# A change to a kernel

A Trainium2 kernel in raw Bass. Each change is traced through the code before it is run; then its result is given, and at the end why.

## The inputs

From the reference program:

~~~python
kernel_name = 'mk_xattn_ffn_d2_seqx_r8_a4a175'
~~~

The reference program's inputs, by name, type and shape:

~~~text
x: float32 [64, 64, 128]
ctx_1024: float32 [64, 64, 128]
fside_BxSxS2_0: float32 [64, 64, 64]
mask_BxSxS2_ik1: int32 [64, 64, 64]
L0_xattn_ln_m_g: float32 [128]
L0_xattn_ln_m_b: float32 [128]
L0_xattn_ln_l_g: float32 [128]
L0_xattn_ln_l_b: float32 [128]
L0_xattn_Wq: float32 [128, 1024]
L0_xattn_Wkv: float32 [128, 2048]
L0_xattn_Wout: float32 [1024, 128]
L0_ffn_choice_w: float32 [8, 128]
L0_ffn_w1: float32 [8, 128, 256]
L0_ffn_w2: float32 [8, 256, 128]
L1_xattn_wq_k: float32 [128, 128]
L1_xattn_wq_b: float32 [128]
L1_xattn_wk_k: float32 [128, 128]
L1_xattn_wk_b: float32 [128]
L1_xattn_wv_k: float32 [128, 128]
L1_xattn_wv_b: float32 [128]
L1_xattn_wo_k: float32 [128, 128]
L1_xattn_wo_b: float32 [128]
L1_ffn_Wr: float32 [128, 16]
L1_ffn_Wg: float32 [16, 128, 64]
L1_ffn_Wu: float32 [16, 128, 64]
L1_ffn_Wd: float32 [16, 64, 128]
L1_ffn_Sg: float32 [128, 128]
L1_ffn_Su: float32 [128, 128]
L1_ffn_Sd: float32 [128, 128]
~~~

## The kernel

This version passes the check below. Parts that the changes do not touch are left out, as marked.

~~~python
from contextlib import ExitStack
import concourse.bass as bass
from concourse import mybir
F32 = mybir.dt.float32
FR = mybir.dt.float32r
I32 = mybir.dt.int32
U32 = mybir.dt.uint32
ALU = mybir.AluOpType
ACT = mybir.ActivationFunctionType
AX = mybir.AxisListType.X
P = 128
EPS = 1e-5
class Clock:
    def __init__(self, eng, step=1, keys=()):
        self.eng, self.step, self.keys, self.regs = eng, step, dict(keys), {}
    def enter(self, u):
        self.u, self.regs = u, {}
        for mul, add in ((per * self.step, add) for per, adds in self.keys.items() for add in adds):
# ... lines 19 to 21 left out
    def ge(self, sem, per, tile, k, alone=False):
        u, c = tile
        if u is None:
            if per * c + k > 0:
                self.eng.wait_ge(sem, per * c + k)
            return
        key = (per * self.step, per * c + k)
        self.eng.wait_ge(sem, self.regs[key])
        if alone:
            self.eng.nop(nofuse=True)
def at(tile, d):
    return (tile[0], tile[1] + d)
def live(tile, lo, hi):
    return tile[0] is not None or lo <= tile[1] < hi
# ... lines 36 to 40 left out
def fold_weights(nc, A, resid, kvraw, ident, wts):
    D, INNER = A["wq"].shape
    DH = 64
    H = INNER // DH
    NB, S, _ = A["x"].shape
    with ExitStack() as ctx:
# ... lines 47 to 67 left out
        def _(sp):
# ... lines 69 to 71 left out
            kv = kvraw[:].rearrange("p (b d) -> p b d", d=D)
            sp.dma_start(kv[0:S], A["ctx"].rearrange("b s d -> s b d")).then_inc(s_in, 16)
            sp.dma_start(kv[S:2 * S], A["x"].rearrange("b s d -> s b d")).then_inc(s_in, 16)
# ... lines 75 to 132 left out
def perceiver(nc, A, resid, kvraw, ident, wts):
    D, S, H = P, 64, 16
    NT = A["x"].shape[0] // 2
    with ExitStack() as ctx:
# ... lines 137 to 154 left out
        rz = [sb(f"exp_rsum{i}", [P, 4]) for i in range(2)]
# ... lines 156 to 162 left out
        sbank, tbank, ubank = ([pb(f"{n}{i}") for i in range(2)] for n in ("ps_s", "ps_t", "ps_u"))
# ... lines 164 to 173 left out
        s_s = sem("s_s")
        s_mx = sem("s_mx")
        s_e = sem("s_e")
        s_rz = sem("s_rz")
# ... lines 178 to 185 left out
        def chunk(i, j):
            return at(i, j // 4), j % 4
# ... lines 188 to 193 left out
        def on(tile):
# ... lines 195 to 207 left out
        def _(pe):
            c = Clock(pe, 2, KEYS["perceiver", "PE"])
            def body(i):
                for j in range(4):
                    tt, kt = chunk(i, j - 2)
                    if on(tt):
# ... lines 214 to 218 left out
                    if on(i):
# ... lines 220 to 223 left out
                        for k in range(4):
                            h = 8 * g + 2 * k
                            out = sbank[j % 2][:, k * P:(k + 1) * P]
                            mm = nc.tensor.matmul(out, q[r][:, b, h:h + 2, :], kvT[r][:, b, :], start=True, stop=True)
                        mm.then_inc(s_s, 1)
                    tu, ku = chunk(i, j - 3)
                    if on(tu):
# ... lines 231 to 239 left out
                    tq = at(i, 1)
                    if on(tq):
# ... lines 242 to 250 left out
                    ty = at(i, -2)
                    if j < 2 and on(ty):
# ... lines 253 to 264 left out
                    tk = at(i, 2)
                    if j == 2 and on(tk):
# ... lines 267 to 273 left out
        def _(act):
            c = Clock(act, 2, KEYS["perceiver", "ACT"])
            def body(i):
                for j in range(4):
                    tk = at(i, 2)
                    if j == 3 and on(tk):
                        c.ge(s_kvt, 1, tk, 1)
                        c.ge(s_s, 4, tk, -4)
# ... lines 282 to 284 left out
                    if on(tt):
# ... lines 286 to 288 left out
                    if on(i):
                        c.ge(s_mx, 4, i, j + 1)
                        c.ge(s_pn, 4, i, j - 1)
                        for k in range(4):
                            e = nc.scalar.activation(pe_[j % 2][:, k, :], sbank[j % 2][:, k * P:(k + 1) * P], ACT.Exp,
# ... lines 294 to 297 left out
                    if on(tu):
# ... lines 299 to 306 left out
        def _(dve):
            c = Clock(dve, 2, KEYS["perceiver", "DVE"])
            def body(i):
                for j in range(4):
                    if on(i):
                        c.ge(s_s, 4, i, j + 1)
                        c.ge(s_e, 4, i, j - 1)
                        nc.vector.tensor_reduce(nmax[j % 2][:], sbank[j % 2][:].rearrange("p (a b) -> p a b", a=4),
                                                AX, ALU.min).then_inc(s_mx, 1)
                    tk = at(i, 2)
                    tr, kr = chunk(i, j - 1)
                    if on(tr):
                        c.ge(s_e, 4, tr, kr + 1)
                        c.ge(s_pn, 4, tr, kr - 1)
                        nc.vector.reciprocal(rz[kr % 2][:], zsum[kr % 2][:]).then_inc(s_rz, 1)
                    tt, kt = chunk(i, j - 2)
                    if on(tt):
# ... lines 324 to 326 left out
                    tq = at(i, 1)
                    if on(tq):
# ... lines 329 to 331 left out
                    ty = at(i, -2)
                    if j == 2 and on(ty):
# ... lines 334 to 336 left out
                    tl = at(i, 3)
                    if on(tl) and j == 0:
# ... lines 339 to 345 left out
                    if on(tl) and j == 2:
# ... lines 347 to 351 left out
                        for b in range(2):
                            nc.vector.tensor_scalar(kn[:, b, :], raw[:, b, :], mv[:, b, 0:1], rstd[:, b:b + 1],
                                                    ALU.subtract, ALU.mult).then_inc(s_ln, 1)
# ... lines 355 to 360 left out
                    if on(tl) and j == 3:
                        c.ge(s_ln, 12, tl, 10)
                        c.ge(s_rs, 4, tl, 4)
                        for b in range(2):
                            nc.vector.tensor_scalar(kn[S:P, b, :], kn[S:P, b, :], mv[S:P, b, 0:1], rstd[S:P, b:b + 1],
                                                    ALU.subtract, ALU.mult).then_inc(s_ln, 1)
            schedule(c, body)
        @block.gpsimd
        def _(pool):
# ... lines 370 to 372 left out
            def body(i):
                for j in range(4):
                    tn, kn_ = chunk(i, j - 1)
                    if on(tn):
                        c.ge(s_rz, 4, tn, kn_ + 1)
                        c.ge(s_t, 4, tn, kn_ - 1)
                        nc.gpsimd.tensor_tensor(pn[kn_ % 2][:], pe_[kn_ % 2][:],
                                                rz[kn_ % 2][:].unsqueeze(2).to_broadcast((P, 4, P)),
                                                ALU.mult).then_inc(s_pn, 1)
                    tl = at(i, 3)
                    if on(tl) and j == 0:
# ... lines 384 to 387 left out
                    if on(tl) and j == 2:
# ... lines 389 to 392 left out
                    tk = at(i, 2)
                    if on(tk) and j == 0:
                        c.ge(s_ln, 12, tk, 12)
                        nc.gpsimd.tensor_tensor(kg[:], kn[:], wts["gain"][:].unsqueeze(1).to_broadcast((P, 2, D)),
                                                ALU.mult).then_inc(s_kv, 1)
# ... lines 398 to 400 left out
                        nc.gpsimd.tensor_tensor(kvf[:, tk[1] % 2], kg[:], wts["shift"][:].unsqueeze(1).to_broadcast((P, 2, D)),
                                                ALU.add).then_inc(s_kv, 1)
                    tq = at(i, 1)
                    if j == 3 and on(tq):
# ... lines 405 to 412 left out
def norm_and_score(nc, tag, resid, ident, score_src, E, z, logits, split=None, after=None):
    D = P
    NG = resid.shape[1] // (4 * D)
    with ExitStack() as ctx:
# ... lines 417 to 458 left out
        def _(dve):
# ... lines 460 to 466 left out
            def lo(g):
# ... lines 468 to 471 left out
            for g in range(NG):
# ... lines 473 to 475 left out
                for k in range(4):
                    nc.vector.tensor_scalar(z3[:, 4 * g + k, :], x3[:, 4 * g + k, :], mv[g % 2][:, k, 0:1],
                                            rstd[g % 2][:, k:k + 1], ALU.subtract, ALU.mult).then_inc(s_ln, 1)
                if split and g >= 1:
                    lo(g - 1)
            if split:
                lo(NG - 1)
# ... lines 483 to 522 left out
def softmax_rows(nc, tag, logits, E, NTL):
    with ExitStack() as ctx:
# ... lines 525 to 532 left out
        def _(dve):
            nc.vector.tensor_reduce(mx[:], lg, AX, ALU.max).then_inc(s_v, 1)
            dve.wait_ge(s_v, 1)
            nc.vector.tensor_tensor(lg, lg, mx[:].unsqueeze(2).to_broadcast((P, NTL, E)), ALU.subtract).then_inc(s_v, 1)
# ... lines 537 to 541 left out
            nc.vector.tensor_tensor(lg, lg, rs[:].unsqueeze(2).to_broadcast((P, NTL, E)), ALU.mult).then_inc(s_v, 1)
# ... lines 543 to 546 left out
def choose_tokens(nc, tag, ident, probs, cw):
    S, K = 64, 16
    with ExitStack() as ctx:
# ... lines 550 to 553 left out
        pT = sb("pT", [P, 4, S])
# ... lines 555 to 558 left out
        s_ptc = sem("s_ptc")
# ... lines 560 to 572 left out
        def _(act):
            act.wait_ge(s_pt, 1)
            nc.scalar.activation(pT[:], tb[0][:, 0:2 * P].rearrange("p (c s) -> p c s", c=4), ACT.Copy).then_inc(s_ptc, 1)
# ... lines 576 to 578 left out
        def _(dve):
            dve.wait_ge(s_ptc, 1)
            src = pT
# ... lines 582 to 591 left out
            nc.vector.tensor_tensor(w[0][:], w[1][:], pT[:], ALU.mult).then_inc(s_v, 1)
def choose_experts(nc, tag, ident, probs, cw):
    E, K = 16, 2
    NT = probs.shape[1] // E
    with ExitStack() as ctx:
# ... lines 597 to 602 left out
        def _(dve):
# ... lines 604 to 613 left out
            nc.vector.tensor_tensor(cw[:].rearrange("p (t e) -> p t e", e=E), left[:], pr, ALU.mult)
def transpose_weights(nc, tag, ident, cw, E, parts):
    NG = parts[0].shape[1] // 512
    hi, lo = parts
    with ExitStack() as ctx:
# ... lines 619 to 638 left out
        def _(dve):
            for g in range(NG):
                dve.wait_ge(s_h, g + 1)
                cols = slice(g * 512, (g + 1) * 512)
                nc.vector.tensor_tensor(lo[:, cols], tb[g % 2][0:E, :], hi[:, cols].bitcast(F32),
                                        ALU.subtract).then_inc(s_l, 1)
def experts(nc, tag, resid, ident, zT, cwT, E, up_src, down_src, shared):
    D, NG = P, zT[0].shape[1] // 512
# ... lines 647 to 653 left out
    with ExitStack() as ctx:
# ... lines 655 to 663 left out
        with ExitStack() as c2:
# ... lines 665 to 685 left out
            def _(dve):
                for n, (r, (hi, lo)) in enumerate(zip(raw, ups + [down])):
                    dve.wait_ge(s_hi, n + 1)
                    nc.vector.tensor_tensor(lo[:], r[:], hi[:].bitcast(F32), ALU.subtract)
# ... lines 690 to 721 left out
        def norm(tile, s):
            return at(tile, s // SU), s % SU
        def on(tile):
# ... lines 725 to 736 left out
        def _(pe):
            c = Clock(pe, 1, {SU: range(-8, SU + 3), G: range(-3, G + 2)})
            def body(i):
                for s in range(SU):
                    if on(i):
# ... lines 742 to 759 left out
                    if on(td):
# ... lines 761 to 770 left out
                    if on(ty) and ky % steps == steps - 1:
# ... lines 772 to 777 left out
                    if not on(i) and i[1] == NU and s >= AFTER:
# ... lines 779 to 781 left out
        def _(act):
            c = Clock(act, 1, {SU: range(-8, SU + 3), G: range(-3, G + 2)})
            def body(i):
                for s in range(SU):
                    if on(i):
# ... lines 787 to 790 left out
                    if on(th):
# ... lines 792 to 795 left out
                    if on(ty) and ky % steps == steps - 1:
# ... lines 797 to 801 left out
        def _(dve):
            c = Clock(dve, 1, {SU: range(-8, SU + 3), G: range(-3, G + 2)})
            def body(i):
                for s in range(SU):
                    if on(i):
# ... lines 807 to 812 left out
                        if gated:
                            mm = nc.vector.tensor_tensor(first[:], ub[r][:], act_out[r][:], ALU.mult)
# ... lines 815 to 817 left out
                        if weighted:
                            src = prod[r] if gated else act_out[r]
                            mm = nc.vector.tensor_tensor(hid[r][:], cb[r][:], src[:], ALU.mult)
                        mm.then_inc(s_hd, 1)
                    ty, ky = norm(i, s - AFTER)
                    if on(ty) and ky % steps == steps - 1:
# ... lines 824 to 830 left out
        def _(pool):
            c = Clock(pool, 1, {SU: range(-8, SU + 3)})
            def body(i):
                for s in range(SU):
                    th, kh = norm(i, s - 1)
                    if on(th):
# ... lines 837 to 840 left out
def mixture(nc, A, tag, resid, ident, score_src, E, choose, up_src, down_src, shared):
    NT = resid.shape[1] // P
    with ExitStack() as ctx:
        def sb(name, shape, dt=F32):
            return ctx.enter_context(nc.sbuf_tensor(tag + name, shape, dt))
        zT = [sb(f"zT_{n}", [P, NT * P], FR) for n in ("hi", "lo")]
        cwT = [sb(f"cwT_{n}", [E, NT * P], FR) for n in ("hi", "lo")]
# ... lines 848 to 858 left out
def attention_constants(nc, A, ident, K):
    H, S = 16, 64
    DH = P // H
    with ExitStack() as ctx:
# ... lines 863 to 876 left out
        def _(sp):
            with nc.allow_non_contiguous_dma(reason="one bias a partition"):
                sp.dma_start(bq[:], A["aq_b"].unsqueeze(1)).then_inc(s_small, 16)
                sp.dma_start(bk[:], A["ak_b"].unsqueeze(1)).then_inc(s_small, 16)
# ... lines 881 to 893 left out
        def _(dve):
# ... lines 895 to 901 left out
            for j in range(2):
                nc.vector.tensor_scalar(K["wo"][:, j, :], wo[:], K["jj"][:, j:j + 1], None, ALU.mult)
            nc.vector.tensor_scalar(K["sq"][:], K["jj"][:], float(DH) ** -0.5, None, ALU.mult).then_inc(s_v, 1)
            dve.wait_ge(s_v, 5)
            nc.vector.tensor_scalar(K["bq"][:], K["sq"][:], bq[:], None, ALU.mult)
            nc.vector.tensor_scalar(K["bk"][:], K["jp"][:], bk[:], None, ALU.mult)
            for r in range(2):
                nc.vector.memset(K[f"vb{r}"][:], 0.0)
            dve.wait_ge(s_mask, 2 * 16)
            nc.vector.tensor_scalar(K["neg"][:], mask[:], -1.0, 1e9, ALU.add, ALU.mult)
def attention(nc, A, resid, ident, K):
    D, S, H = P, 64, 16
    NQ = resid.shape[1] // (2 * D)
    with ExitStack() as ctx:
# ... lines 916 to 921 left out
        st, mv = sb("ln_stats", [P, 2, 6]), sb("ln_meanvar", [P, 2, 2])
        ve, rstd, mhalf = sb("ln_vareps", [P, 2]), sb("ln_rstd", [P, 2]), sb("minus_half", [P, 2])
        z = sb("z", [P, 2, D])
        cstage = sb("ctx_tiles", [P, 2, D])
        zT = sb("zT", [P, 256])
        ctxT = sb("ctxT", [P, 4, 2, S])
        qx = [sb(f"qx{i}", [P, 4, 2, S]) for i in range(2)]
        kx = [sb(f"kx{i}", [P, 4, 2, S]) for i in range(2)]
        vb = [K["vb0"], K["vb1"]]
        sm = [sb(f"scores{i}", [P, 4, 2, S]) for i in range(2)]
        mx = [sb(f"max{i}", [P, 4, 2]) for i in range(2)]
        ex = [sb(f"exp{i}", [P, 4, 2, S]) for i in range(2)]
        pg = [sb(f"probs{i}", [P, 4, 2, S]) for i in range(2)]
        pT = [sb(f"probsT{i}", [P, 512]) for i in range(2)]
        zs = [sb(f"exp_sum{i}", [P, 4, 4, 2]) for i in range(2)]
        rz = sb("exp_rsum", [P, 32])
        on = sb("out_normed", [P, 4, D])
        oT = sb("outT", [P, 2, 4, S])
        sbank, tbank = ([pb(f"{n}{i}") for i in range(2)] for n in ("ps_s", "ps_t"))
        obank, prep, qkbank, ybank = pb("ps_o"), pb("ps_prep"), pb("ps_qk"), pb("ps_y")
        s_half = sem("s_half")
        s_ln = sem("s_ln")
        s_rs = sem("s_rs")
        s_bo = sem("s_bo")
        s_cs = sem("s_cs")
        s_zt = sem("s_zt")
        s_ztc = sem("s_ztc")
        s_qk = sem("s_qk")
        s_qx = sem("s_qx")
        s_v = sem("s_v")
        s_vb = sem("s_vb")
        s_s = sem("s_s")
        s_ma = sem("s_ma")
        s_mx = sem("s_mx")
        s_sub = sem("s_sub")
        s_e = sem("s_e")
        s_sum = sem("s_sum")
        s_gp = sem("s_gp")
        s_t = sem("s_t")
        s_ptc = sem("s_ptc")
        s_pv = sem("s_pv")
        s_rz = sem("s_rz")
        s_on = sem("s_on")
        s_ot = sem("s_ot")
        s_otc = sem("s_otc")
        s_y = sem("s_y")
        s_x = sem("s_x")
        def step(i, j):
            return at(i, j // 4), j % 4
        def quad_cols(q, width):
            u, c = q
            return slice(c * width, (c + 1) * width) if u is None else bass.ds(u * (2 * width) + c * width, width)
        def quad_batches(q):
            u, c = q
            return slice(4 * c, 4 * c + 4) if u is None else bass.ds(u * 8 + 4 * c, 4)
        def ctx_tiles(q):
            u, c = q
            return slice(2 * c, 2 * c + 2) if u is None else bass.ds(u * 4 + 2 * c, 2)
        def on_(q):
            return live(q, 0, NQ)
        def schedule(clock, body):
            for i in range(-2, 4):
                body((None, i))
            with clock.eng.Fori(2, NQ // 2 - 1) as u:
                clock.enter(u)
                body((u, 0))
                body((u, 1))
                clock.leave()
            for i in range(NQ - 2, NQ + 2):
                body((None, i))
        block = ctx.enter_context(nc.Block())
        @block.tensor
        def _(pe):
            c = Clock(pe, 2, KEYS["attention", "PE"])
            def body(i):
                for j in range(4):
                    tt, kt = step(i, j - 2)
                    if on_(tt):
                        c.ge(s_gp, 4, tt, kt + 1)
                        c.ge(s_ptc, 4, tt, kt - 1)
# ... lines 1002 to 1017 stand in the diff
                        c.ge(s_vb, 2, ti, 0)
                        c.ge(s_cs, 1, ti, 1)
                        for t in range(2):
                            nc.tensor.transpose(prep[:, t * P:(t + 1) * P], z[:, t], ident[:])
                        for t in range(2):
                            mm = nc.tensor.transpose(prep[:, (2 + t) * P:(3 + t) * P], cstage[:, t], ident[:])
                        mm.then_inc(s_zt, 1)
                    if j == 1 and on_(ti):
                        c.ge(s_ztc, 1, ti, 1)
                        c.ge(s_qx, 4, ti, 0)
                        nc.tensor.matmul(qkbank[:, 0:256], K["wq"][:], zT[:], start=True, stop=True)
                        nc.tensor.matmul(qkbank[:, 256:512], K["wk"][:], ctxT[:, :, 0, :], start=True, stop=True).then_inc(s_qk, 1)
                    if j == 2 and on_(ti):
# ... lines 1031 to 1047 stand in the diff
                        c.ge(s_x, 1, ty, 0)
                        for b in range(4):
                            mm = nc.tensor.transpose(ybank[:, b * P:(b + 1) * P], on[:, b], ident[:])
                        mm.then_inc(s_ot, 1)
                    if j == 1 and on_(ty):
                        c.ge(s_otc, 1, ty, 1)
                        for t in range(2):
                            for jj in range(2):
                                mm = nc.tensor.matmul(ybank[:, t * P:(t + 1) * P], oT[:, jj, 2 * t:2 * t + 2, :],
                                                      K["wo"][:, jj, :], start=(jj == 0), stop=(jj == 1))
                        mm.then_inc(s_y, 1)
            schedule(c, body)
        @block.scalar
        def _(act):
            c = Clock(act, 2, KEYS["attention", "ACT"])
            def body(i):
                for j in range(4):
                    tt, kt = step(i, j - 2)
                    if on_(tt):
                        c.ge(s_t, 4, tt, kt + 1)
                        c.ge(s_pv, 4, tt, kt - 1)
                        nc.scalar.activation(pT[kt % 2][:], tbank[kt % 2][:], ACT.Copy).then_inc(s_ptc, 1)
                    ti = at(i, 1)
                    if j == 0 and on_(ti):
                        c.ge(s_zt, 1, ti, 1)
                        c.ge(s_v, 1, ti, 0)
                        nc.scalar.activation(zT[:], prep[:, 0:256], ACT.Copy)
                        nc.scalar.activation(ctxT[:], prep[:, 256:512].rearrange("p (b s) -> p b s", b=4).unsqueeze(2)
                                             .to_broadcast((P, 4, 2, S)), ACT.Copy).then_inc(s_ztc, 1)
                    tc = at(i, 2)
                    if j == 3 and on_(tc):
                        c.ge(s_zt, 1, tc, 0)
                        nc.scalar.activation(cstage[:], K["ctx"][:, ctx_tiles(tc), :], ACT.Copy).then_inc(s_cs, 1)
                    if j == 1 and on_(ti):
                        c.ge(s_qk, 1, ti, 1)
                        r = ti[1] % 2
                        for k in range(2):
                            for dst, off, scale, bias in ((qx, 0, "sq", "bq"), (kx, 256, "jp", "bk")):
                                nc.scalar.activation(dst[r][:, :, k, :],
                                                     qkbank[:, off:off + 256].rearrange("p (b s) -> p b s", b=4),
                                                     ACT.Identity, bias=K[bias][:, k:k + 1],
                                                     scale=K[scale][:, k:k + 1]).then_inc(s_qx, 1)
                    ty = at(i, -2)
                    if j == 0 and on_(ty):
                        c.ge(s_ot, 1, ty, 1)
                        c.ge(s_y, 1, ty, 0)
                        nc.scalar.activation(oT[:], ybank[:].rearrange("p (b j s) -> p j b s", b=4, j=2),
                                             ACT.Copy).then_inc(s_otc, 1)
                    if on_(i):
                        c.ge(s_sub, 4, i, j + 1)
                        c.ge(s_gp, 4, i, j - 1)
                        c.ge(s_sum, 4, i, j - 1)
                        nc.scalar.activation(ex[j % 2][:], sm[j % 2][:], ACT.Exp).then_inc(s_e, 1)
            schedule(c, body)
        @block.vector
        def _(dve):
            c = Clock(dve, 2, KEYS["attention", "DVE"])
            def body(i):
                for j in range(4):
                    if on_(i):
                        c.ge(s_s, 4, i, j + 1)
                        c.ge(s_e, 4, i, j - 1)
                        neg = K["neg"][:, quad_batches(i), :].unsqueeze(2).to_broadcast((P, 4, 2, S))
                        nc.vector.tensor_tensor(sm[j % 2][:], sbank[j % 2][:].rearrange("p (b j s) -> p b j s", b=4, j=2),
                                                neg, ALU.add).then_inc(s_ma, 1)
                        c.ge(s_ma, 4, i, j + 1)
                        nc.vector.tensor_reduce(mx[j % 2][:], sm[j % 2][:], AX, ALU.max).then_inc(s_mx, 1)
                    ts, ks = step(i, j - 1)
                    if on_(ts):
                        c.ge(s_e, 4, ts, ks + 1)
                        nc.vector.tensor_reduce(zs[ts[1] % 2][:, :, ks, :], ex[ks % 2][:], AX, ALU.add).then_inc(s_sum, 1)
                    tp = at(i, -1)
                    if j == 1 and on_(tp):
                        c.ge(s_sum, 4, tp, 4)
                        nc.vector.reciprocal(rz[:], zs[tp[1] % 2][:].rearrange("p b r j -> p (b r j)")).then_inc(s_rz, 1)
                    if j == 3 and on_(tp):
                        c.ge(s_pv, 4, tp, 4)
                        c.ge(s_rz, 1, tp, 1)
                        c.ge(s_ot, 1, tp, 0)
                        nc.vector.tensor_tensor(on[:].rearrange("p b (g e) -> p (b g) e", e=16),
                                                obank[:].rearrange("p (g e) -> p g e", e=16),
                                                rz[:].unsqueeze(2).to_broadcast((P, 32, 16)), ALU.mult).then_inc(s_on, 1)
                    ti = at(i, 1)
                    if j == 3 and on_(ti):
                        c.ge(s_v, 1, ti, 1)
                        if live(tp, 0, NQ):
                            c.ge(s_pv, 4, tp, 4)
                        for jp in range(2):
                            rows = slice(jp * S, (jp + 1) * S)
                            src = prep[rows, :].rearrange("p (b r j e) -> p b r j e", b=4, r=4, j=2)[:, :, :, jp, :]
                            dst = vb[ti[1] % 2][rows].rearrange("p b (r j e) -> p b r j e", r=4, j=2)[:, :, :, jp, :]
                            bias = K["bv"][rows].rearrange("p (r j e) -> p r j e", r=4, j=2)[:, :, jp, :]
                            nc.vector.tensor_tensor(dst, src, bias.unsqueeze(1).to_broadcast((S, 4, 4, 16)),
                                                    ALU.add).then_inc(s_vb, 1)
                    ty = at(i, -2)
                    if j == 2 and on_(ty):
                        c.ge(s_y, 1, ty, 1)
                        c.ge(s_bo, 1, ty, 1)
                        cols = quad_cols(ty, 2 * D)
                        nc.vector.tensor_tensor(resid[:, cols], ybank[:, 0:256], resid[:, cols], ALU.add).then_inc(s_x, 1)
                    tl = at(i, 2)
                    if on_(tl) and j in (0, 2):
                        x = resid[:, quad_cols(tl, 2 * D)].rearrange("p (t d) -> p t d", t=2)
                        if j == 0:
                            for t in range(2):
                                nc.vector.bn_stats(st[:, t, :], x[:, t, :]).then_inc(s_ln, 1)
                            c.ge(s_ln, 6, tl, 2, alone=True)
                            for t in range(2):
                                nc.vector.bn_aggr(mv[:, t, :], st[:, t, :]).then_inc(s_ln, 1)
                        else:
                            c.ge(s_rs, 2, tl, 2)
                            c.ge(s_zt, 1, tl, 0)
                            for t in range(2):
                                nc.vector.tensor_scalar(z[:, t, :], x[:, t, :], mv[:, t, 0:1], rstd[:, t:t + 1],
                                                        ALU.subtract, ALU.mult).then_inc(s_ln, 1)
            schedule(c, body)
        @block.gpsimd
        def _(pool):
            c = Clock(pool, 2, KEYS["attention", "Pool"])
            nc.gpsimd.memset(mhalf[:], -0.5).then_inc(s_half, 1)
            pool.wait_ge(s_half, 1)
            def body(i):
                for j in range(4):
                    ts, ks = step(i, j - 1)
                    if on_(ts):
                        c.ge(s_e, 4, ts, ks + 1)
                        c.ge(s_t, 4, ts, ks - 1, alone=True)
                        gp = K["gp"][:, quad_batches(ts), :].unsqueeze(2).to_broadcast((P, 4, 2, S))
                        nc.gpsimd.tensor_tensor(pg[ks % 2][:], ex[ks % 2][:], gp, ALU.mult).then_inc(s_gp, 1)
                    if on_(i):
                        c.ge(s_mx, 4, i, j + 1)
                        nc.gpsimd.tensor_tensor(sm[j % 2][:], sm[j % 2][:],
                                                mx[j % 2][:].unsqueeze(3).to_broadcast((P, 4, 2, S)),
                                                ALU.subtract).then_inc(s_sub, 1)
                    tl = at(i, 2)
                    if on_(tl) and j == 1:
                        c.ge(s_ln, 6, tl, 4, alone=True)
                        nc.gpsimd.tensor_scalar(ve[:], mv[:, :, 1], EPS, None, ALU.add).then_inc(s_rs, 1)
                        c.ge(s_rs, 2, tl, 1)
                        nc.gpsimd.tensor_tensor(rstd[:], ve[:], mhalf[:], ALU.pow).then_inc(s_rs, 1)
                    if on_(tl) and j == 3:
                        c.ge(s_ln, 6, tl, 6, alone=True)
                        x = resid[:, quad_cols(tl, 2 * D)].rearrange("p (t d) -> p t d", t=2)
                        nc.gpsimd.tensor_tensor(x, x, K["bo"][:].unsqueeze(1).to_broadcast((P, 2, D)),
                                                ALU.add).then_inc(s_bo, 1)
            schedule(c, body)
def second_attention(nc, A, resid, ident):
    with ExitStack() as ctx:
        shapes = {"gp": [P, 64, 64], "neg": [P, 64, 64], "ctx": [P, 32, P], "wq": [P, P], "wk": [P, P], "wv": [P, P],
                  "bv": [P, P], "bo": [P, P], "jj": [P, 2], "jp": [P, 2], "sq": [P, 2], "bq": [P, 2], "bk": [P, 2],
                  "wo": [P, 2, P], "vb0": [P, 4, P], "vb1": [P, 4, P]}
        K = {k: ctx.enter_context(nc.sbuf_tensor("attn_" + k, s, F32)) for k, s in shapes.items()}
        attention_constants(nc, A, ident, K)
        attention(nc, A, resid, ident, K)
KEYS = {
    ("attention", "PE"): {1: range(-2, 4), 2: (2, 4), 4: (-3, -2, -1, 0, 1, 2, 3, 4, 5, 6, 8), 6: (12, 18)},
    ("attention", "ACT"): {1: range(-2, 4), 4: range(-3, 9)},
    ("attention", "DVE"): {1: range(-1, 4), 2: (6, 8), 4: range(-1, 9), 6: (14, 20)},
    ("attention", "Pool"): {2: (5, 7), 4: range(-2, 9), 6: (16, 18, 22, 24)},
    ("perceiver", "PE"): {1: range(-2, 4), 2: (0, 2, 4, 6, 8), 4: range(-4, 12)},
    ("perceiver", "ACT"): {1: (-2, -1, 0, 3, 4), 2: (4, 6), 4: range(-3, 13)},
    ("perceiver", "DVE"): {1: (-1, 0, 2, 3, 4), 2: (6, 8), 4: (*range(-2, 13), 14, 16, 18, 20),
                           12: (38, 40, 42, 44, 46, 50, 52, 54, 56, 58)},
    ("perceiver", "Pool"): {1: (1, 2), 2: range(2, 8), 4: (*range(-2, 8), 13, 15, 17, 19),
                            12: (36, 40, 46, 48, 52, 58)},
# ... lines 1213 to 1265 left out
~~~

## The check

Each version is built for the chip and then run in the instruction-level simulator with its race detector on. The run must end, and the outputs must be finite and agree with the reference within bounds. A version can fail by a data race, a semaphore race, a deadlock, NaN or inf, wrong values, a read of memory that it has not written, or a refusal by the build. The simulator fills memory that was never written with NaN and refuses most reads of bytes that still belong to an earlier tile.

## Change 1, to the kernel above

~~~diff
--- before.py
+++ after.py
@@ -1002,16 +1002,30 @@
                         for b in range(4):
                             mm = nc.tensor.transpose(tbank[kt % 2][:, b * P:(b + 1) * P], pg[kt % 2][:, b], ident[:])
                         mm.then_inc(s_t, 1)
+                    tv, kv = step(i, j - 3)
                     if on_(i):
                         r = i[1] % 2
                         rows = slice(32 * j, 32 * j + 32)
                         if j == 0:
                             c.ge(s_qx, 4, i, 4)
                         c.ge(s_ma, 4, i, j - 1)
-                        for b in range(4):
-                            mm = nc.tensor.matmul(sbank[j % 2][:, b * P:(b + 1) * P], qx[r][rows, b], kx[r][rows, b],
+                    if on_(tv):
+                        c.ge(s_ptc, 4, tv, kv + 1)
+                        if kv == 0:
+                            c.ge(s_vb, 2, tv, 2)
+                            c.ge(s_on, 1, tv, 0)
+                    for b in range(4):
+                        if on_(i):
+                            ms = nc.tensor.matmul(sbank[j % 2][:, b * P:(b + 1) * P], qx[r][rows, b], kx[r][rows, b],
                                                   start=True, stop=True)
-                        mm.then_inc(s_s, 1)
+                        if on_(tv):
+                            lo = b * P + 32 * kv
+                            mv_ = nc.tensor.matmul(obank[:, lo:lo + 32], pT[kv % 2][:, b * P:(b + 1) * P],
+                                                   vb[tv[1] % 2][:, b, 32 * kv:32 * kv + 32], start=True, stop=True)
+                    if on_(i):
+                        ms.then_inc(s_s, 1)
+                    if on_(tv):
+                        mv_.then_inc(s_pv, 1)
                     ti = at(i, 1)
                     if j == 0 and on_(ti):
                         c.ge(s_ln, 6, ti, 6)
@@ -1031,17 +1045,6 @@
                         for b in range(4):
                             mm = nc.tensor.matmul(prep[:, b * P:(b + 1) * P], ctxT[:, b], K["wv"][:], start=True, stop=True)
                         mm.then_inc(s_v, 1)
-                    tv, kv = step(i, j - 3)
-                    if on_(tv):
-                        c.ge(s_ptc, 4, tv, kv + 1)
-                        if kv == 0:
-                            c.ge(s_vb, 2, tv, 2)
-                            c.ge(s_on, 1, tv, 0)
-                        for b in range(4):
-                            lo = b * P + 32 * kv
-                            mm = nc.tensor.matmul(obank[:, lo:lo + 32], pT[kv % 2][:, b * P:(b + 1) * P],
-                                                  vb[tv[1] % 2][:, b, 32 * kv:32 * kv + 32], start=True, stop=True)
-                        mm.then_inc(s_pv, 1)
                     ty = at(i, -2)
                     if j == 0 and on_(ty):
                         c.ge(s_on, 1, ty, 1)
~~~

### Trace

**Step 1. The hunks.**
Hunk 1 (PE, `attention`): `tv, kv = step(i, j - 3)` moves up. The waits on `s_ptc`, `s_vb` and `s_on` now stand between the score waits and the score matmuls. One `for b in range(4)` loop alternates a score matmul (`qx`, `kx` to `sbank[j % 2]`) with a value matmul (`pT`, `vb` to `obank`). `ms.then_inc(s_s, 1)` and `mv_.then_inc(s_pv, 1)` follow the loop.
Hunk 2: the old value-matmul block after the `prep` matmuls is removed, with its three waits and its `s_pv` increment.

**Step 2. Names and operands.**
`r` and `rows` are set under `on_(i)` and used only under `on_(i)`. `ms` and `mv_` are assigned in the loop and incremented under the same conditions. The increments attach to the last matmul of each kind (b = 3). The Trainium skill's TensorE page says matmuls start and complete in program order, so each increment still covers all four of its matmuls. Operand slices are textually the old ones: `obank[:, lo:lo + 32]` with `lo = b * P + 32 * kv`, and `vb[tv[1] % 2][:, b, 32 * kv:32 * kv + 32]`. Nothing new is illegal here.

**Step 3. Does the interleaving upset PSUM accumulation or banks?**
Score outputs go to `sbank[j % 2]` and value outputs to `obank`, which are separate `pb` allocations. Every matmul carries `start=True, stop=True`, so none adds to an earlier partial sum, and clearing the written bits of a bank loses nothing, since the skill's PSUM page says data is not cleared. The score matmul contracts 32 rows at `32 * j` and the value matmul contracts 128; their outputs are in different banks, so the row-tile collision on one bank does not arise between them. This closes.

**Step 4. Do the `sbank` and `obank` readers still have their waits?**
The write of `sbank[j % 2]` still follows `c.ge(s_ma, 4, i, j - 1)`, which says DVE finished reading that bank two steps ago. The write of `obank` at `kv == 0` still follows `c.ge(s_on, 1, tv, 0)`, DVE's read of the previous tile's `obank`. `pT` is covered by `s_ptc`, and `vb` by `s_vb`. No protection was dropped; all three waits moved with the block. What changed is their place in the PE stream.

**Step 5. Which waits now stand in front of the score matmuls?**
In step j of body i, PE formerly issued the scores, incremented `s_s`, and only later waited on `s_ptc`, `s_vb` and `s_on`. Now the scores cannot issue until those three are met. Each producer must therefore be reachable without the score group of the same step.

**Step 6. `s_ptc`.**
At global step n = 4i + j the value matmul belongs to step n − 3. ACT makes that `pT` at its own step n − 1 (`tt = step(i, j - 2)`), first in the step, from PE's transposes at step n − 1. ACT before that point needs `s_sub` of step n − 2, which hangs on scores of n − 2. Nothing requires the scores of n. This one closes.

**Step 7. `s_vb`.**
`kv == 0` occurs at j = 3, with `tv = at(i, 0) = i`. The wait is `s_vb >= 2i + 2`. DVE writes `vb` for `ti = i + 1` at j = 3, so `vb` for i comes in body i − 1, j = 3. Its waits are `s_v >= i + 1` (PE's `prep` matmuls in body i − 1, j = 2) and `s_pv` for all of tile i − 2, whose kv = 3 matmul is PE's body i − 1, j = 2. DVE in that step also needs the scores of body i − 1, j = 3, which come before PE's body i. No cycle through this wait.

**Step 8. `s_on`.**
At j = 3 the wait is `c.ge(s_on, 1, tv, 0)`, that is `s_on >= i`. `s_on` is incremented once per tile, by DVE:
`if j == 3 and on_(tp):` with `tp = at(i, -1)`, ending `.then_inc(s_on, 1)`.
The i-th increment is for tile i − 1, and DVE reaches it in its own body i, j = 3. Question: what does DVE wait for earlier in that same step?

The first block of every DVE step is:
`if on_(i):` then `c.ge(s_s, 4, i, j + 1)`.
At j = 3 this is `s_s >= 4i + 4`. The (4i + 4)-th increment of `s_s` is the score group of body i, j = 3, the very group that PE now holds behind `s_on >= i`.

**Step 9. Numbers, first trips.**
Bodies run in the prologue with plain integers: `for i in range(-2, 4): body((None, i))`.
- i = 0, j = 0, 1, 2: `tv = -1`, so `on_(tv)` is false. Scores issue and `s_s` reaches 3.
- i = 0, j = 3: `tv = 0`, `kv = 0`. The wait is `s_on >= 0`; `ge` emits nothing for a total of 0. `s_vb >= 2` is met from body −1. Scores issue and `s_s` = 4.
- i = 1, j = 0, 1, 2: `tv = 0`, `kv` = 1, 2, 3; no `s_on` wait. `s_s` goes to 7 and `s_pv` to 4.
- i = 1, j = 3: `tv = 1`, `kv = 0`. PE waits `s_ptc >= 5`, `s_vb >= 4`, then `s_on >= 1`. `s_s` stays at 7.
- DVE, i = 1, j = 3: first wait is `s_s >= 4·1 + 4 = 8`. The `on` multiplication for tile 0, which would make `s_on` = 1, is behind it in DVE's program order.

PE waits for `s_on` = 1 and DVE waits for `s_s` = 8. Neither can move.

**Step 10. Could anything break the circle?**
The printed code increments `s_s` only in this PE block and `s_on` only in that DVE block. The skill's PSUM page calls VectorE's queue strict FIFO, so `on` cannot overtake the earlier `sm` addition. On TensorE only LDWEIGHTS is pulled ahead, while matmuls keep program order, and the wait sits before the matmuls in the sequencer's stream. In the former order PE's scores of (1, 3) were issued before `s_on` was awaited, so DVE could pass `s_s >= 8` and then produce `on`.

A middle trip repeats it: i = 2 would need `s_on >= 2` against `s_s >= 12`. The last tile, NQ − 1, has the same form. Only body 0 is spared.

**Step 11. Other places.**
The waits keep the same (per, add) pairs in `attention`/PE, so `KEYS` needs nothing new. The removed block leaves the `ti` and `ty` blocks with their own waits.

**Step 12. Weighing.**
The stop in body 1, j = 3 is independent of timing and lies in the straight-line prologue, before the loop and before any output is finished. No race or wrong operand was found ahead of it. The forecast is a hang: PE blocked on `s_on >= 1`, DVE blocked on `s_s >= 8`, with the other engines starving behind them.

Verdict before the run: it deadlocks (chance of passing: 2 in 100).

### Result

The version deadlocked.

~~~text
DeadlockException: Deadlock detected!
simulate(): machine quiescent with 39 timeline(s) still parked — deadlock:
  core 0 I-4937: parked on SemWait { wait: SyncWait { sync_type: semaphore, id: 188, ant_name: Some("at_s_on"), wait_mode: sem_ge_imm, wait_value: Some(1), wait_reg: None }, receive_overhead_ns: 29 }
  core 0 I-5666: parked on SemWait { wait: SyncWait { sync_type: semaphore, id: 180, ant_name: Some("at_s_sub"), wait_mode: sem_ge_imm, wait_value: Some(8), wait_reg: None }, receive_overhead_ns: 4 }
  core 0 I-6070: parked on SemWait { wait: SyncWait { sync_type: semaphore, id: 177, ant_name: Some("at_s_s"), wait_mode: sem_ge_imm, wait_value: Some(8), wait_reg: None }, receive_overhead_ns: 11 }
  core 0 I-6536: parked on SemWait { wait: SyncWait { sync_type: semaphore, id: 179, ant_name: Some("at_s_mx"), wait_mode: sem_ge_imm, wait_value: Some(8), wait_reg: None }, receive_overhead_ns: 35 }
[cut]
~~~

## Trying a fix

Steps 8 to 10 found it. In the message, PE is parked on `at_s_on` >= 1 and DVE on `at_s_s` >= 8, at body 1, j = 3. Pool's `at_s_mx` >= 8 and ACT's `at_s_sub` >= 8 starve behind DVE. The message is cut after these four.

~~~diff
--- before.py
+++ after.py
@@ -1108,4 +1108,12 @@
             def body(i):
                 for j in range(4):
+                    tp = at(i, -1)
+                    if j == 3 and on_(tp):
+                        c.ge(s_pv, 4, tp, 4)
+                        c.ge(s_rz, 1, tp, 1)
+                        c.ge(s_ot, 1, tp, 0)
+                        nc.vector.tensor_tensor(on[:].rearrange("p b (g e) -> p (b g) e", e=16),
+                                                obank[:].rearrange("p (g e) -> p g e", e=16),
+                                                rz[:].unsqueeze(2).to_broadcast((P, 32, 16)), ALU.mult).then_inc(s_on, 1)
                     if on_(i):
                         c.ge(s_s, 4, i, j + 1)
@@ -1120,15 +1128,7 @@
                         c.ge(s_e, 4, ts, ks + 1)
                         nc.vector.tensor_reduce(zs[ts[1] % 2][:, :, ks, :], ex[ks % 2][:], AX, ALU.add).then_inc(s_sum, 1)
-                    tp = at(i, -1)
                     if j == 1 and on_(tp):
                         c.ge(s_sum, 4, tp, 4)
                         nc.vector.reciprocal(rz[:], zs[tp[1] % 2][:].rearrange("p b r j -> p (b r j)")).then_inc(s_rz, 1)
-                    if j == 3 and on_(tp):
-                        c.ge(s_pv, 4, tp, 4)
-                        c.ge(s_rz, 1, tp, 1)
-                        c.ge(s_ot, 1, tp, 0)
-                        nc.vector.tensor_tensor(on[:].rearrange("p b (g e) -> p (b g) e", e=16),
-                                                obank[:].rearrange("p (g e) -> p g e", e=16),
-                                                rz[:].unsqueeze(2).to_broadcast((P, 32, 16)), ALU.mult).then_inc(s_on, 1)
                     ti = at(i, 1)
                     if j == 3 and on_(ti):
~~~

DVE now forms `on` for tile i − 1 before waiting for the scores of (i, 3). Its inputs need `s_pv` from PE's (i, 2), `s_rz` from DVE's j = 1 and `s_ot` from PE's (i, 0), so the circle opens. Every wait moves with its instruction, and no count or `KEYS` pair changes. The remaining risk is an order that a reader took for granted from DVE's old sequence; the printed readers have their own waits, so a pass is likely. Chance of passing: 90 in 100.

The patched version passed the check.

The pass confirms, in the simulator, that PE passes its `s_on` wait and that no race or wrong value appears; the patched version was not run on a chip. The patch cures the fault and keeps the interleaved matmuls. It gives up one freedom: at j = 3 the `sm` addition now stands behind the `on` multiplication and its three waits.

## Why change 1 failed

The deciding rule is that each engine meets its waits in program order, so a wait in front of an increment must not depend on that increment. In the first kernel the value matmuls came after the scores, so the score group raised `s_s` before PE waited on `s_on`. The two waits block each other whatever the timing, so a chip should hang too (not run).

The trace in hindsight. The trace's forecast was right, and by the real cause; steps 8 and 9 decided it. The result settles step 10's question whether anything breaks the circle. Step 11's claim that `KEYS` needs nothing new holds: `ge` looks up `self.regs[key]` while the program is built, so a missing pair would have stopped the build, and this version got as far as `simulate()`. The loop's waits were not reached in the failing run, since the stop came in the prologue; the patched version, with the same PE waits, passed. That pass also bears out, in the simulator only, steps 3, 4, 6 and 7. The cause needs none of the left-out lines.

To carry over. When a block with waits is moved ahead of an engine's own increment, follow each moved wait to its producer and on through every wait that stands before that producer, across engines and steps; if the chain needs the delayed increment, the program deadlocks.
